# A change to a kernel

A Trainium2 kernel in raw Bass. Each change is traced through the code before it is run; then its result is given, and at the end why.

## The inputs

From the reference program:

~~~python
kernel_name = 'mk_adj_resnorm_d2_adj_r2_6dec98'
~~~

The reference program's inputs, by name, type and shape:

~~~text
x: float32 [32, 256, 384]
adj: float32 [32, 256, 256]
L0_gnn_W_left: float32 [2, 384, 384]
L0_gnn_W_right: float32 [2, 384, 384]
L0_gnn_W_lin: float32 [2, 384, 384]
L0_gnn_b_lin: float32 [2, 384]
L0_gnn_ln_a: float32 [2, 384]
L0_gnn_ln_b: float32 [2, 384]
L1_gnn_Wl: float32 [2, 384, 384]
L1_gnn_bl: float32 [2, 384]
L1_gnn_Ws: float32 [2, 384, 384]
L1_gnn_bs: float32 [2, 384]
L1_gnn_Wr: float32 [2, 384, 384]
L1_gnn_br: float32 [2, 384]
L1_gnn_ln_w: float32 [2, 384]
L1_gnn_ln_b: float32 [2, 384]
~~~

## The kernel

This version passes the check below. Parts that the changes do not touch are left out, as marked.

~~~python
import concourse.bass as bass
from concourse import mybir
from contextlib import ExitStack
F32 = mybir.dt.float32
F32R = mybir.dt.float32r
I8 = mybir.dt.int8
ALU = mybir.AluOpType
ACT = mybir.ActivationFunctionType
AX = mybir.AxisListType
P = 128
B, S, D = 32, 256, 384
ROWS = S // P
KC = D // P
STREAMS = 2
PAIRS = B // STREAMS
LAYERS = 4
VW = D + 2
SCALE = 1.0 / float(D) ** 0.5
GEMM_BANKS = 4
BANK = 512
# ... lines 21 to 59 stand in the diff
        if item[0] in kinds and item not in CARRIED:
            at[item] = n
            n += weight(item[1])
    for item in CARRIED:
        if item[0] in kinds:
            at[item] = n
            n += weight(item[1])
    return at, n
# ... lines 68 to 79 stand in the diff
    ctx = ExitStack()
    with ctx:
        def sb(name, shape, dt=F32):
            return ctx.enter_context(nc.sbuf_tensor(name, shape, dt))
        def ps(name, shape):
# ... lines 85 to 97 stand in the diff
        ln_rows = sb("ln_rows", [P, 2, 2, D])
        ln_cols = sb("ln_cols", [P, 2, 2, KC])
        ident = sb("ident", [P, P])
        from_adj = sb("from_adj", [P, ROWS, S], I8)
        take_side = sb("take_side", [P, ROWS, P], I8)
        exps = sb("exps", [P, 2, 2])
# ... lines 104 to 109 stand in the diff
        work = [arena[:, STREAMS + s, :] for s in per]
        hT = [sb(f"hT{s}", [P, 2, KC, S], F32R) for s in per]
        val = [sb(f"val{s}", [P, 2, ROWS, VW], F32R) for s in per]
        adj = [sb(f"adj{s}", [P, ROWS, S]) for s in per]
        adjT = [sb(f"adjT{s}", [P, ROWS, S]) for s in per]
        sym = [sb(f"sym{s}", [P, ROWS, S]) for s in per]
        x_in = [sb(f"x_in{s}", [P, ROWS, D]) for s in per]
        x_mid = [sb(f"x_mid{s}", [P, ROWS, D]) for s in per]
        small = [sb(f"small{s}", [P, 64]) for s in per]
        junk = sb("junk", [P, ROWS, P])
# ... lines 120 to 129 stand in the diff
            return small[s][:, MV:MV + 4].rearrange("p (r c) -> p r c", c=2)[:, :, 0]
        def variances(s):
            return small[s][:, MV:MV + 4].rearrange("p (r c) -> p r c", c=2)[:, :, 1]
        gemm_ps = [ps(f"gemm_ps{b}", [P, BANK]) for b in range(GEMM_BANKS)]
        turn_ps = ps("turn_ps", [P, 2 * BANK])
        ctx_ps = ps("ctx_ps", [P, ROWS, BANK])
        row_sums = ctx_ps[:, :, D]
        x_loaded = [sem(f"x_loaded{s}") for s in per]
        adj_loaded = [sem(f"adj_loaded{s}") for s in per]
        resid_used = [sem(f"resid_used{s}") for s in per]
# ... lines 140 to 146 stand in the diff
        pool_const = sem("pool_const")
        pool_step = sem("pool_step")
        waited = sem("waited")
# ... lines 150 to 155 stand in the diff
        probs_ready = sem("probs_ready")
        probsT_ready = sem("probsT_ready")
# ... lines 158 to 163 stand in the diff
        var_ready = sem("var_ready")
        pow_done = sem("pow_done")
        rs_ready = sem("rs_ready")
        z_ready = [sem(f"z_ready{r}") for r in range(ROWS)]
        y_ready = [sem(f"y_ready{s}") for s in per]
        y_stored = [sem(f"y_stored{s}") for s in per]
        dve_step = sem("dve_step")
        block = ctx.enter_context(nc.Block())
        def nth(item):
            return 2 * item[1] + item[2]
        def released(engine, i, item):
            k = GEMM_AT[item]
            engine.wait_ge(gemm_free[k % GEMM_BANKS], i * BANK_N + k // GEMM_BANKS + 1)
        def apart(engine):
            engine.sem_inc(waited, 1)
# ... lines 179 to 185 stand in the diff
        @block.sync
        def _(sp):
            def load_x(s, i):
                sp.dma_start(x_in[s][:, :, :], x_d[i, s].rearrange("r p d -> p r d")).then_inc(x_loaded[s], 16)
            def load_adj(s, i):
                a, t = (m[i, s].rearrange("r p j -> p r j") for m in (adj_d, adjT_d))
# ... lines 192 to 211 stand in the diff
                    load_x(s, i)
                for s in per:
                    sp.wait_ge(adj_used[s], 2 * i)
                    load_adj(s, i)
        @block.tensor
        def _(pe):
# ... lines 218 to 230 left out
            def weight(w, k, cols):
# ... lines 232 to 240 left out
            def featured(i, item):
                _, l, s, _ = item
                pe.wait_ge(turn_free, i * TURN_N + TURN_AT[(TURN, l - 1, s, 0)] + 1)
            def project(i, item):
                _, l, s, g = item
                featured(i, item)
                out = bank(i, item)
                for half in range(2):
                    side, o = divmod(2 * g + half, KC)
# ... lines 250 to 262 stand in the diff
            def score_other_side(i, item):
                _, l, s, _ = item
                released(pe, i, (PROJECT, l, s, 2))
                out = bank(i, item)
                for r in range(ROWS):
                    last = product(out[:, tile(r)], [projected(r, k, r) + features(s, k, tile(r)) for k in range(KC)])
                last.then_inc(gemm_filled, 1)
            def score_attention(i, item):
                _, l, s, _ = item
                out = bank(i, item)
                for r in range(ROWS):
                    last = product(out[:, r * S:(r + 1) * S],
                                   [projected(1 - r, k, r) + features(s, k, slice(0, S)) for k in range(KC)])
                last.then_inc(gemm_filled, 1)
            def score_convolution(i, item):
                _, l, s, _ = item
                featured(i, item)
                out = bank(i, item)
                for r in range(ROWS):
                    last = product(out[:, r * S:(r + 1) * S],
                                   [features(s, k, tile(r)) + features(s, k, slice(0, S)) for k in range(KC)])
                last.then_inc(gemm_filled, 1)
            def turn_probs(i, item):
                _, l, s, _ = item
                pe.wait_ge(probs_ready, i * 4 + 2 * (l - 2) + s + 1)
                pe.wait_ge(turn_free, i * TURN_N + TURN_AT[item])
                for b in range(6):
                    last = nc.tensor.transpose(turn_out(b), work[s][:, tile(b)], ident[:, :])
                last.then_inc(turn_filled, 1)
            def turn_out(b):
                return turn_ps[:, b * P:(b + 1) * P]
# ... lines 294 to 307 stand in the diff
            def context(i, item):
                _, l, s, _ = item
                n = nth(item)
# ... lines 311 to 313 left out
                else:
                    pe.wait_ge(turn_free, i * TURN_N + TURN_AT[(TURN_PROBS, l, s, 0)] + 1)
                    released(pe, i, (LEFT, l, s, 1))
                    released(pe, i, (RIGHT, l, s, 1))
                for r in range(ROWS):
# ... lines 319 to 328 left out
                    else:
                        lower, upper, other = (3 * r + b for b in range(3))
                        terms = [pT(lower) + v(val_r, r), pT(upper) + v(val[s], r),
                                 pT(other) + v(val[s] if r == 0 else val_r, 1 - r)]
                    product(ctx_ps[:, r, 0:VW], terms).then_inc(ctx_filled, 1)
            def pair(i, items):
                for item in items:
# ... lines 336 to 342 stand in the diff
                        values(now, item, 3 * l + 2, l)
# ... lines 344 to 350 stand in the diff
                        score_other_side(now, item)
                    elif stage == SCORE:
                        (score_attention if l < 2 else score_convolution)(now, item)
                    elif stage == TURN_PROBS:
                        turn_probs(now, item)
                    elif stage == CONTEXT:
                        context(now, item)
                    elif stage == TURN:
                        turn(now, item)
            pe.wait_ge(pool_const, 1)
            pe.wait_ge(bias_ready, 1)
# ... lines 362 to 371 stand in the diff
                return gemm_ps[k % GEMM_BANKS]
            def split_hi(i, item, dst, width=BANK):
                nc.scalar.copy(dst, product_of(i, item)[:, 0:width]).then_inc(hi_done, 1)
            def turn(i, item):
                _, l, s, _ = item
                hi = hT[s][:, 0, :, :].rearrange("p k r -> p (k r)")
                act.wait_ge(turn_filled, i * TURN_N + TURN_AT[item] + 1)
# ... lines 379 to 390 stand in the diff
                    now = i - 1 if item in CARRIED else i
                    n = nth(item)
                    if stage == PROJECT:
                        split_hi(now, item, proj[:, 0, g * BANK:(g + 1) * BANK])
                    elif stage in (VALUE, LEFT):
                        split_hi(now, item, val[s][:, 0, g, 0:D], D)
                    elif stage == RIGHT:
                        split_hi(now, item, val_r[:, 0, g, 0:D], D)
                    elif stage == SELF:
                        bank = product_of(now, item)
                        nc.scalar.copy(z[s][:, g, :], bank[:, 0:D]).then_inc(gemm_free[GEMM_AT[item] % GEMM_BANKS], 1)
                    elif stage == SCORE and l < 2:
                        released(act, now, item)
                        flat = scores[:, :, :].rearrange("p r j -> p (r j)")
                        nc.scalar.activation(flat, flat, ACT.Exp, scale=SCALE).then_inc(exp_done, 1)
                    elif stage == SCORE:
                        k = GEMM_AT[item]
                        act.wait_ge(max_ready, now * 4 + n - 4 + 1)
                        bank = gemm_ps[k % GEMM_BANKS]
                        for r in range(ROWS):
                            last_exp = nc.scalar.activation(scores[:, r, :], bank[:, r * S:(r + 1) * S],
                                                            ACT.Exp, scale=SCALE, bias=col(s, NMAX + r, 1),
                                                            accum_out=col(s, Z + r, 1))
                        last_exp.then_inc(gemm_free[k % GEMM_BANKS], 1)
                    elif stage == TURN_PROBS:
                        act.wait_ge(turn_filled, now * TURN_N + TURN_AT[item] + 1)
                        nc.scalar.copy(probsT[:, 0, :], turn_ps[:, 0:6 * P]).then_inc(turn_hi, 1)
                    elif stage == NORM and l == 0:
                        act.wait_ge(rs_ready, now * 2 + s + 1)
                        nc.scalar.activation(z[s][:, 0, :], ctx_ps[:, 0, 0:D], ACT.Identity,
# ... lines 421 to 427 stand in the diff
            base = [0, 0]
            def step(ins):
                ins.then_inc(dve_step, 1)
                base[1] += 1
                return ins
            def settle():
                dve.wait_ge(dve_step, base[0] + base[1])
            vec = nc.vector
            step(vec.memset(exps[:, 0, :], 0.5))
            step(vec.memset(exps[:, 1, :], -0.5))
# ... lines 438 to 455 stand in the diff
                vec.tensor_tensor(lo, gemm_ps[k % GEMM_BANKS][:, 0:width], hi, ALU.subtract)\
# ... lines 457 to 479 stand in the diff
                vec.copy_predicated(diag, take_side[:, :, :], other[:, 0:ROWS * P].rearrange("p (a j) -> p a j", j=P))\
                   .then_inc(gemm_free[GEMM_AT[before] % GEMM_BANKS], 1)
                released(dve, i, before)
# ... lines 483 to 488 left out
                hi, lo = probsT[:, 0, 0:4 * P], probsT[:, 1, 0:4 * P]
                vec.tensor_copy(hi, blocks_flat(scores)).then_inc(adjT_used[s], 1)
                dve.wait_ge(adjT_used[s], i * 2 + l + 1)
                vec.tensor_tensor(lo, blocks_flat(scores), hi, ALU.subtract).then_inc(probsT_ready, 1)
            def row_max(i, item):
                _, l, s, _ = item
# ... lines 495 to 499 left out
                dve.wait_ge(gemm_filled, i * GEMM_N + k + 1)
# ... lines 501 to 503 left out
                vec.tensor_scalar(col(s, NMAX), col(s, MAXV), -SCALE, None, ALU.mult).then_inc(max_ready, 1)
            def mask_probs(i, item):
                _, l, s, _ = item
# ... lines 507 to 518 left out
                                  flat_a[:, P:3 * P].rearrange("p (r j) -> p r j", r=ROWS), ALU.mult)\
                   .then_inc(probs_ready, 1)
                settle()
# ... lines 522 to 529 stand in the diff
                for r in range(ROWS):
                    ins = vec.bn_aggr(small[s][:, MV + 2 * r:MV + 2 * r + 2], stats(s, r))
                    if ready is dve_step or r == 0:
# ... lines 533 to 546 stand in the diff
                    if l == 1:
                        last.then_inc(z_ready[r], 1)
                if l == 3:
                    last.then_inc(y_ready[s], 1)
# ... lines 551 to 557 stand in the diff
                                                   ALU.subtract, ALU.mult)
                    if l == 1:
# ... lines 560 to 587 stand in the diff
                settle()
                step(vec.scalar_tensor_tensor(col(s, DEN), col(s, ROOT), (D / (D - 1.0)) ** 0.5, col(s, EPS),
                                              ALU.mult, ALU.add))
                settle()
# ... lines 592 to 610 stand in the diff
                settle()
                step(vec.scalar_tensor_tensor(col(s, EPS), col(s, QSUM), 1e-12, col(s, QSUM), ALU.mult, ALU.mult))
# ... lines 613 to 618 stand in the diff
                if l == 2:
                    for r in range(ROWS):
# ... lines 621 to 628 stand in the diff
                for item in items:
                    stage, l, s, g = item
                    now = i - 1 if item in CARRIED else i
# ... lines 632 to 637 stand in the diff
                        if l == 2 and s == 0 and g == 0:
                            vec.memset(val_r[:, 0, :, D:VW].bitcast(F32), 1.0)
                            vec.memset(val_r[:, 1, :, D:VW].bitcast(F32), 0.0)
                        split_lo(now, item, val_r[:, 0, g, 0:D], val_r[:, 1, g, 0:D], D)
                    elif stage == SCORE:
                        (score_attention if l < 2 else row_max)(now, item)
# ... lines 644 to 661 stand in the diff
        def _(pool):
            gp = nc.gpsimd
            gp.memset(ident[:, :], 0.0).then_inc(pool_step, 1)
            gp.memset(half_sel[:, :], 1.0).then_inc(pool_step, 1)
            gp.memset(pick_f[:, :], 0.0).then_inc(pool_step, 1)
            gp.memset(from_adj[:, :, :], 1.0).then_inc(pool_step, 1)
            gp.memset(take_side[:, :, :], 1.0).then_inc(pool_step, 1)
# ... lines 669 to 673 left out
            gp.affine_select(out=pick_f[:, :], in_=pick_f[:, :], compare_op=ALU.not_equal, fill=1.0, base=0,
                             pattern=[[-1, NBIAS]], channel_multiplier=1).then_inc(pool_step, 1)
# ... lines 676 to 684 left out
            def power(i, item):
                stage, l, s, _ = item
                src, dst, exponent = col(s, VARP), col(s, ROOT), exps[:, 1, :]
                if stage == CONTEXT and l < 2:
                    src, exponent = variances(s), exps[:, 0, :]
                elif stage == CONTEXT:
                    dst = col(s, RS)
                pool.wait_ge(var_ready, i * POW_N + POW_AT[item] + 1)
# ... lines 693 to 704 stand in the diff
                    if stage == SCORE and l == 1:
                        pool.wait_ge(adjT_used[s], 2 * now + 2)
                        apart(pool)
                        for r in range(ROWS):
                            a = adj[s][:, r, r * P:(r + 1) * P]
                            gp.affine_select(out=adjT[s][:, r, 0:P], in_=a, compare_op=ALU.is_gt, fill=0.0, base=0,
                                             pattern=[[-1, P]], channel_multiplier=1)
# ... lines 712 to 717 stand in the diff
WEIGHTS_BY = {(PROJECT, 0): 2, (VALUE, 0): 3, (PROJECT, 1): 5, (VALUE, 1): 6,
              (LEFT, 2): 7, (SELF, 2): 8, (RIGHT, 2): 9, (LEFT, 3): 10, (SELF, 3): 11, (RIGHT, 3): 12}
def kernel(x, adj, L0_gnn_W_left, L0_gnn_W_right, L0_gnn_W_lin, L0_gnn_b_lin, L0_gnn_ln_a, L0_gnn_ln_b,
# ... lines 721 to 752 left out
~~~

## The check

Each version is built for the chip and then run in the instruction-level simulator with its race detector on. The run must end, and the outputs must be finite and agree with the reference within bounds. A version can fail by a data race, a semaphore race, a deadlock, NaN or inf, wrong values, a read of memory that it has not written, or a refusal by the build. The simulator fills memory that was never written with NaN and refuses most reads of bytes that still belong to an earlier tile.

## Change 1, to the kernel above

~~~diff
--- before.py
+++ after.py
@@ -21,39 +21,49 @@
 PROJECT, VALUE, OTHER, SCORE = "project", "value", "score_other_side", "score"
 LEFT, SELF, RIGHT = "value_left", "value_self", "value_right"
 GEMMS = (PROJECT, VALUE, OTHER, SCORE, LEFT, SELF, RIGHT)
-TURN, TURN_PROBS, CONTEXT, MASK, NORM, FINISH = "turn", "turn_probs", "context", "mask", "norm", "finish"
+TURN, TURN_PROBS, CONTEXT, MASK, NORM, STATS, FINISH = "turn", "turn_probs", "context", "mask", "norm", "stats", "finish"
+WEIGHT = "weight"
 def order():
     out = []
     for l in range(LAYERS):
         for s in range(STREAMS):
             other = 1 - s
             due = l - 1 if s == 0 else l
-            context, norm, finish = (CONTEXT, due, other, 0), (NORM, due, other, 0), (FINISH, due, other, 0)
-            turn = (TURN, due % LAYERS - LAYERS if due in (-1, LAYERS - 1) else due, other, 0)
-            ends = [finish] if due % 2 else []
+            context, norm, stats, finish, turn = ((k, due, other, 0) for k in (CONTEXT, NORM, STATS, FINISH, TURN))
+            m0, m1, m2 = ((PROJECT, l, s, g) for g in range(3))
+            (v0, v1), (l0, l1), (s0, s1), (r0, r1) = ([(k, l, s, g) for g in range(ROWS)]
+                                                       for k in (VALUE, LEFT, SELF, RIGHT))
+            others, score, mask, probs = ((k, l, s, 0) for k in (OTHER, SCORE, MASK, TURN_PROBS))
             if l == 0 and s == 0:
-                out += [(TURN, -1, 0, 0), CARRIED[0], (PROJECT, 0, 0, 0), CARRIED[1], (PROJECT, 0, 0, 1),
-                        (PROJECT, 0, 0, 2), CARRIED[2], (VALUE, 0, 0, 0), (TURN, -1, 1, 0), (VALUE, 0, 0, 1),
-                        (OTHER, 0, 0, 0), (SCORE, 0, 0, 0)]
+                context, norm, stats, finish = CARRIED
+                out += [(TURN, -1, 0, 0), context, m0, norm, m1, v0, stats, m2, finish, (TURN, -1, 1, 0), v1, others, score]
             elif l < 2 and due == 1:
-                out += [(PROJECT, l, s, 0), (PROJECT, l, s, 1), context, (PROJECT, l, s, 2), norm, (VALUE, l, s, 0),
-                        finish, (VALUE, l, s, 1), (OTHER, l, s, 0), turn, (SCORE, l, s, 0)]
+                out += [m0, m1, v0, context, m2, norm, v1, stats, finish, others, turn, score]
             elif l < 2:
-                out += [(PROJECT, l, s, 0), (PROJECT, l, s, 1), context, (PROJECT, l, s, 2), norm, (VALUE, l, s, 0),
-                        (VALUE, l, s, 1), turn, (OTHER, l, s, 0), (SCORE, l, s, 0)]
+                out += [m0, m1, v0, context, m2, norm, v1, turn, others, score]
             elif due == 1:
-                out += [(SCORE, l, s, 0), (MASK, l, s, 0), (LEFT, l, s, 0), context, (LEFT, l, s, 1), norm,
-                        (SELF, l, s, 0), (TURN_PROBS, l, s, 0), finish, (SELF, l, s, 1), (RIGHT, l, s, 0),
-                        (RIGHT, l, s, 1), turn, (CONTEXT, l, s, 0)]
+                out += [score, mask, l0, context, l1, norm, s0, stats, finish, probs, s1, r0, r1, turn, (CONTEXT, l, s, 0)]
+            elif due == 3:
+                out += [score, mask, context, l0, norm, l1, s0, probs, stats, s1, r0, finish, r1]
+            elif s == 0:
+                out += [score, mask, context, l0, norm, l1, s0, probs, s1, turn, r0, r1]
             else:
-                early = l == 2 and s == 1
-                out += [(SCORE, l, s, 0), (MASK, l, s, 0)] + ([] if early else [context])
-                out += [(LEFT, l, s, 0), norm, (LEFT, l, s, 1), (SELF, l, s, 0), (TURN_PROBS, l, s, 0), (SELF, l, s, 1)]
-                out += ends if due == 3 else [turn]
-                out += [(RIGHT, l, s, 0), (RIGHT, l, s, 1)]
+                out += [score, mask, l0, norm, l1, s0, probs, s1, turn, r0, r1]
     return out
-CARRIED = [(CONTEXT, LAYERS - 1, 1, 0), (NORM, LAYERS - 1, 1, 0), (FINISH, LAYERS - 1, 1, 0)]
+CARRIED = [(k, LAYERS - 1, 1, 0) for k in (CONTEXT, NORM, STATS, FINISH)]
 ORDER = order()
+NW = 12
+CHUNKS = NW * KC
+AHEAD = 2 * KC
+def first_order():
+    chunks = list(range(AHEAD, CHUNKS))
+    out = []
+    for item in ORDER:
+        if item not in CARRIED:
+            out.append(item)
+            if chunks:
+                out.append((WEIGHT, chunks.pop(0), 0, 0))
+    return out
 def ordinals(kinds, weight=lambda layer: 1):
     at, n = {}, 0
     for item in ORDER:
@@ -68,12 +78,19 @@
 GEMM_AT, GEMM_N = ordinals(GEMMS)
 HI_AT, HI_N = ordinals((PROJECT, VALUE, LEFT, RIGHT))
 TURN_AT, TURN_N = ordinals((TURN, TURN_PROBS))
-POW_AT, POW_N = ordinals((CONTEXT, FINISH))
-STEPS = {(SCORE, 0): 2, (SCORE, 1): 1, (SCORE, 2): 3, (SCORE, 3): 1, (MASK, 2): 3, (MASK, 3): 3,
-         (CONTEXT, 0): 4, (CONTEXT, 1): 4, (CONTEXT, 2): 6, (CONTEXT, 3): 6,
-         (NORM, 0): 2, (NORM, 1): 9, (NORM, 3): 10}
-DVE_STEPS = sum(STEPS.get(item[:2], 0) for item in ORDER)
-CARRIED_STEPS = sum(STEPS.get(item[:2], 0) for item in CARRIED)
+POW_AT, POW_N = ordinals((CONTEXT, STATS))
+SELF_AT, SELF_N = ordinals((SELF,))
+TURN_HI_AT, TURN_HI_N = {}, 0
+for _item in ORDER:
+    if _item[0] == TURN_PROBS or _item[0] == TURN and _item[1] in (-1, 1):
+        TURN_HI_AT[_item] = TURN_HI_N
+        TURN_HI_N += 1
+STEPS = {(PROJECT, 0): 1, (SCORE, 0): 1, (SCORE, 1): 1, (SCORE, 2): 3, (SCORE, 3): 1, (MASK, 2): 3, (MASK, 3): 3,
+         (CONTEXT, 0): 5, (CONTEXT, 1): 4, (CONTEXT, 2): 6, (CONTEXT, 3): 8,
+         (NORM, 0): 2, (NORM, 1): 5, (NORM, 3): 4, (STATS, 1): 4, (STATS, 3): 4}
+def steps(items):
+    return sum(STEPS.get(item[:2], 0) for item in items if item[0] != PROJECT or item[3] == 0)
+DVE_STEPS, CARRIED_STEPS = steps(ORDER), steps(CARRIED)
 assert GEMM_N % GEMM_BANKS == 0
 BANK_N = GEMM_N // GEMM_BANKS
 def build(nc, x_d, adj_d, adjT_d, w_d, bias_d, lncol_d, lnrow_d, out_d):
@@ -85,13 +102,11 @@
             return ctx.enter_context(nc.psum_tensor(name, shape, F32))
         def sem(name):
             return ctx.enter_context(nc.semaphore(name))
-        NW = 12
         w_hi = sb("w_hi", [P, NW, KC, D], F32R)
         w_lo = sb("w_lo", [P, NW, KC, D], F32R)
         NBIAS = 8
-        bias_f = sb("bias_f", [2 * NBIAS, D])
         bias_pair = sb("bias_pair", [2 * NBIAS, D], F32R)
-        bias_neg = sb("bias_neg", [2 * NBIAS, D], F32R)
+        self_rows = sb("self_rows", [P, 2, D])
         pick = sb("pick", [2 * NBIAS, NBIAS, P], F32R)
         pick_f = sb("pick_f", [2 * NBIAS, NBIAS])
         half_sel = sb("half_sel", [2 * NBIAS, 1])
@@ -104,6 +119,8 @@
         proj = sb("proj", [P, 2, 6 * S + 8], F32R)
         scores = sb("scores", [P, ROWS, S])
         probsT = sb("probsT", [P, 2, 6 * P], F32R)
+        bias_f = scores[:, :, :].rearrange("p r j -> p (r j)")[0:2 * NBIAS, 0:D]
+        bias_neg = proj[0:2 * NBIAS, 0, 0:D]
         per = range(STREAMS)
         arena = sb("arena", [P, 2 * STREAMS, ROWS * D])
         z = [arena[:, s, :].rearrange("p (r d) -> p r d", r=ROWS) for s in per]
@@ -120,10 +137,10 @@
         val_r = proj[:, :, 0:ROWS * VW].rearrange("p h (r v) -> p h r v", r=ROWS)
         def col(s, first, n=ROWS):
             return small[s][:, first:first + n]
-        STATS, MV, ROOT, RS, NB, EPS, DEN = 0, 12, 16, 18, 20, 22, 24
-        ADIAG, PDIAG, Z, NMAX, MAXV, QSUM, VARP = 26, 28, 30, 32, 34, 36, 38
+        BN, MV, ROOT, RS, NB, EPS, DEN = 0, 12, 16, 18, 20, 22, 24
+        ADIAG, PDIAG, Z, NMAX, MAXV, QSUM, VARP, NMEAN = 26, 28, 30, 32, 34, 36, 38, 40
         def stats(s, r):
-            return small[s][:, STATS + 6 * r:STATS + 6 * r + 6]
+            return small[s][:, BN + 6 * r:BN + 6 * r + 6]
         def mean(s, r):
             return small[s][:, MV + 2 * r:MV + 2 * r + 1]
         def means(s):
@@ -140,7 +157,12 @@
         adj_used = [sem(f"adj_used{s}") for s in per]
         adjT_used = [sem(f"adjT_used{s}") for s in per]
         tri_ready = [sem(f"tri_ready{s}") for s in per]
-        w_loaded = [sem(f"w_loaded{i}") for i in range(2)]
+        slots = [arena[:, n // 2, (n % 2) * D:(n % 2 + 1) * D] for n in range(8)] \
+            + [x_mid[n // 2][:, n % 2, :] for n in range(4)]
+        ring = len(slots) - 8
+        def slot(n):
+            return (n, 0) if n < 8 else (8 + (n - 8) % ring, (n - 8) // ring)
+        w_loaded = [sem(f"w_loaded{i}") for i in range(len(slots))]
         w_hi_done = sem("w_hi_done")
         w_ready = sem("w_ready")
         const_loaded = sem("const_loaded")
@@ -150,6 +172,7 @@
         bias_ready = sem("bias_ready")
         gemm_filled = sem("gemm_filled")
         gemm_free = [sem(f"gemm_free{b}") for b in range(GEMM_BANKS)]
+        self_ready = sem("self_ready")
         hi_done = sem("hi_done")
         max_ready = sem("max_ready")
         exp_done = sem("exp_done")
@@ -158,6 +181,7 @@
         turn_filled = sem("turn_filled")
         turn_hi = sem("turn_hi")
         relu_done = sem("relu_done")
+        chunk_hi_done = sem("chunk_hi_done")
         turn_free = sem("turn_free")
         ctx_filled = sem("ctx_filled")
         ctx_free = [sem(f"ctx_free{r}") for r in range(ROWS)]
@@ -179,7 +203,7 @@
         def plain(layer):
             return layer in (-1, 1)
         def run(engine, pair):
-            pair(0, [item for item in ORDER if item not in CARRIED])
+            pair(0, first_order())
             with engine.Fori(1, PAIRS) as i:
                 pair(i, ORDER)
             pair(PAIRS, CARRIED)
@@ -192,20 +216,28 @@
                 sp.dma_start(adj[s][:, :, :], a).then_inc(adj_loaded[s], 16)
                 sp.dma_start(adjT[s][:, :, :], t).then_inc(adj_loaded[s], 16)
                 sp.dma_start(sym[s][:, :, :], t).then_inc(adj_loaded[s], 16)
-            for s in per:
-                load_x(s, 0)
-            sp.dma_start(bias_f[0:NBIAS, :], bias_d).then_inc(const_loaded, 16)
-            sp.dma_start(bias_f[NBIAS:2 * NBIAS, :], bias_d).then_inc(const_loaded, 16)
+            def load_chunk(n):
+                at, use = slot(n)
+                if use:
+                    sp.wait_ge(w_ready, n - ring + 1)
+                sp.dma_start(slots[at], w_d[n // KC, (n % KC) * P:(n % KC + 1) * P, :]).then_inc(w_loaded[at], 16)
+            load_x(0, 0)
+            for n in range(AHEAD):
+                load_chunk(n)
+            sp.dma_start(bias_f[0:NBIAS], bias_d).then_inc(const_loaded, 16)
+            sp.dma_start(bias_f[NBIAS:2 * NBIAS], bias_d).then_inc(const_loaded, 16)
+            for n in range(AHEAD, 8):
+                load_chunk(n)
+            load_x(1, 0)
+            load_adj(0, 0)
             sp.dma_start(ln_cols[:, :, :, :], lncol_d).then_inc(const_loaded, 16)
             sp.dma_start(ln_rows[:, :, :, :], lnrow_d.partition_broadcast(P)).then_inc(const_loaded, 16)
-            for w in range(NW):
-                if w >= 2:
-                    sp.wait_ge(w_ready, w - 1)
-                stage = arena[:, 2 * (w % 2):2 * (w % 2) + 2, :].rearrange("p a n -> p (a n)")[:, 0:KC * D]
-                sp.dma_start(stage.rearrange("p (k d) -> p k d", k=KC),
-                             w_d[w].rearrange("(k p) d -> p k d", p=P)).then_inc(w_loaded[w % 2], 16)
-            for s in per:
-                load_adj(s, 0)
+            sp.dma_start(self_rows[:, :, :], bias_d[3:7:3, :].partition_broadcast(P)).then_inc(const_loaded, 16)
+            for n in range(8, 12):
+                load_chunk(n)
+            load_adj(1, 0)
+            for n in range(12, CHUNKS):
+                load_chunk(n)
             with sp.Fori(1, PAIRS) as i:
                 for s in per:
                     sp.wait_ge(resid_used[s], i)
@@ -250,13 +282,13 @@
                     last = product(out[:, half * S:(half + 1) * S],
                                    [weight(3 * l + side, k, tile(o)) + features(s, k, slice(0, S)) for k in range(KC)])
                 last.then_inc(gemm_filled, 1)
-            def values(i, item, w, bias):
+            def values(i, item, w, bias=None):
                 _, l, s, r = item
                 featured(i, item)
                 out = bank(i, item)
                 product(out[:, 0:D],
                         [features(s, k, tile(r)) + weight(w, k, slice(0, D)) for k in range(KC)]
-                        + [(pick[:, bias, :], bias_pair[:, :])]).then_inc(gemm_filled, 1)
+                        + ([] if bias is None else [(pick[:, bias, :], bias_pair[:, :])])).then_inc(gemm_filled, 1)
             def projected(side, k, r):
                 at = slice((side * KC + k) * S + r * P, (side * KC + k) * S + (r + 1) * P)
                 return proj[:, 0, at], proj[:, 1, at]
@@ -294,14 +326,13 @@
             def turn(i, item):
                 _, l, s, _ = item
                 src = {-1: x_in, 0: z, 1: x_mid, 2: z}[l][s]
+                pe.wait_ge(turn_free, i * TURN_N + TURN_AT[item])
                 if l == -1:
                     pe.wait_ge(x_loaded[s], 16 * (i + 1))
-                else:
-                    for r in range(ROWS):
+                for r in range(ROWS):
+                    if l >= 0:
                         pe.wait_ge(z_ready[r], i * 6 + 2 * l + s + 1)
-                pe.wait_ge(turn_free, i * TURN_N + TURN_AT[item])
-                for c in range(KC):
-                    for r in range(ROWS):
+                    for c in range(KC):
                         last = nc.tensor.transpose(turn_ps[:, c * S + r * P:c * S + (r + 1) * P],
                                                    src[:, r, tile(c)], ident[:, :])
                 last.then_inc(turn_filled, 1)
@@ -336,7 +367,7 @@
                     stage, l, s, g = item
                     now = i - 1 if item in CARRIED else i
                     if (stage, l) in WEIGHTS_BY and s == 0 and g == 0:
-                        pe.wait_ge(w_ready, WEIGHTS_BY[(stage, l)])
+                        pe.wait_ge(w_ready, KC * WEIGHTS_BY[(stage, l)])
                     if stage == PROJECT:
                         project(now, item)
                     elif stage == VALUE:
@@ -344,7 +375,7 @@
                     elif stage == LEFT:
                         values(now, item, 3 * l, 3 * l - 4)
                     elif stage == SELF:
-                        values(now, item, 3 * l + 1, 3 * l - 3)
+                        values(now, item, 3 * l + 1)
                     elif stage == RIGHT:
                         values(now, item, 3 * l + 2, 3 * l - 2)
                     elif stage == OTHER:
@@ -362,10 +393,10 @@
             run(pe, pair)
         @block.scalar
         def _(act):
-            for w in range(NW):
-                stage = arena[:, 2 * (w % 2):2 * (w % 2) + 2, :].rearrange("p a n -> p (a n)")[:, 0:KC * D]
-                act.wait_ge(w_loaded[w % 2], 16 * (w // 2 + 1))
-                nc.scalar.copy(w_hi[:, w, :, :].rearrange("p k d -> p (k d)"), stage).then_inc(w_hi_done, 1)
+            def chunk_hi(n):
+                at, use = slot(n)
+                act.wait_ge(w_loaded[at], 16 * (use + 1))
+                nc.scalar.copy(w_hi[:, n // KC, n % KC, :], slots[at]).then_inc(w_hi_done, 1)
             def product_of(i, item):
                 k = GEMM_AT[item]
                 act.wait_ge(gemm_filled, i * GEMM_N + k + 1)
@@ -379,12 +410,15 @@
                 if plain(l):
                     nc.scalar.copy(hi, turn_ps[:, 0:KC * S]).then_inc(turn_hi, 1)
                 else:
-                    for c in range(KC):
-                        nc.scalar.activation(work[s][:, c * S:(c + 1) * S], turn_ps[:, c * S:(c + 1) * S],
-                                             ACT.Relu, scale=ln_cols[:, l // 2, 0, c:c + 1],
-                                             bias=ln_cols[:, l // 2, 1, c:c + 1]).then_inc(relu_done, 1)
-                    act.wait_ge(relu_done, KC * (i * 4 + 2 * (l // 2) + s + 1))
-                    nc.scalar.copy(hi, work[s]).then_inc(turn_hi, 1)
+                    before = KC * (i * 4 + 2 * (l // 2) + s)
+                    for c in range(KC + 1):
+                        if c < KC:
+                            nc.scalar.activation(work[s][:, c * S:(c + 1) * S], turn_ps[:, c * S:(c + 1) * S],
+                                                 ACT.Relu, scale=ln_cols[:, l // 2, 0, c:c + 1],
+                                                 bias=ln_cols[:, l // 2, 1, c:c + 1]).then_inc(relu_done, 1)
+                        if c:
+                            act.wait_ge(relu_done, before + c)
+                            nc.scalar.copy(hi[:, (c - 1) * S:c * S], work[s][:, (c - 1) * S:c * S]).then_inc(chunk_hi_done, 1)
             def pair(i, items):
                 for item in items:
                     stage, l, s, g = item
@@ -421,7 +455,11 @@
                                              scale=col(s, RS, 1), bias=col(s, NB, 1)).then_inc(z_ready[0], 1)
                     elif stage == TURN:
                         turn(now, item)
-            act.wait_ge(const_loaded, 64)
+                    elif stage == WEIGHT:
+                        chunk_hi(l)
+            for n in range(AHEAD):
+                chunk_hi(n)
+            act.wait_ge(const_loaded, 80)
             run(act, pair)
         @block.vector
         def _(dve):
@@ -438,18 +476,19 @@
             for s in per:
                 vec.memset(val[s][:, 0, :, D:VW].bitcast(F32), 1.0)
                 vec.memset(val[s][:, 1, :, D:VW].bitcast(F32), 0.0)
-            dve.wait_ge(const_loaded, 64)
-            step(vec.tensor_scalar(bias_neg[:, :], bias_f[:, :], -1.0, None, ALU.mult))
+            dve.wait_ge(const_loaded, 80)
+            step(vec.tensor_scalar(bias_neg, bias_f, -1.0, None, ALU.mult))
             dve.wait_ge(pool_const, 1)
             settle()
             vec.tensor_copy(pick[:, :, :], pick_f[:, :].unsqueeze(2).to_broadcast([2 * NBIAS, NBIAS, P]))
-            vec.scalar_tensor_tensor(bias_pair[:, :], bias_neg[:, :], half_sel[:, :], bias_f[:, :],
+            vec.scalar_tensor_tensor(bias_pair[:, :], bias_neg, half_sel[:, :], bias_f,
                                      ALU.mult, ALU.add).then_inc(bias_ready, 1)
-            for w in range(NW):
-                stage = arena[:, 2 * (w % 2):2 * (w % 2) + 2, :].rearrange("p a n -> p (a n)")[:, 0:KC * D]
-                dve.wait_ge(w_hi_done, w + 1)
-                vec.tensor_tensor(w_lo[:, w, :, :].rearrange("p k d -> p (k d)"), stage,
-                                  w_hi[:, w, :, :].rearrange("p k d -> p (k d)"), ALU.subtract).then_inc(w_ready, 1)
+            def chunk_lo(n):
+                dve.wait_ge(w_hi_done, n + 1)
+                vec.tensor_tensor(w_lo[:, n // KC, n % KC, :], slots[slot(n)[0]], w_hi[:, n // KC, n % KC, :],
+                                  ALU.subtract).then_inc(w_ready, 1)
+            for n in range(AHEAD):
+                chunk_lo(n)
             def split_lo(i, item, hi, lo, width=BANK):
                 k = GEMM_AT[item]
                 dve.wait_ge(hi_done, i * HI_N + HI_AT[item] + 1)
@@ -457,23 +496,29 @@
                    .then_inc(gemm_free[k % GEMM_BANKS], 1)
             def turn(i, item):
                 _, l, s, _ = item
-                dve.wait_ge(turn_hi, i * TURN_N + TURN_AT[item] + 1)
                 hi = hT[s][:, 0, :, :].rearrange("p k r -> p (k r)")
                 lo = hT[s][:, 1, :, :].rearrange("p k r -> p (k r)")
-                whole = turn_ps[:, 0:KC * S] if plain(l) else work[s]
-                vec.tensor_tensor(lo, whole, hi, ALU.subtract).then_inc(turn_free, 1)
+                if plain(l):
+                    dve.wait_ge(turn_hi, i * TURN_HI_N + TURN_HI_AT[item] + 1)
+                    vec.tensor_tensor(lo, turn_ps[:, 0:KC * S], hi, ALU.subtract).then_inc(turn_free, 1)
+                else:
+                    for c in range(KC):
+                        at = slice(c * S, (c + 1) * S)
+                        dve.wait_ge(chunk_hi_done, KC * (i * 4 + 2 * (l // 2) + s) + c + 1)
+                        last = vec.tensor_tensor(lo[:, at], work[s][:, at], hi[:, at], ALU.subtract)
+                    last.then_inc(turn_free, 1)
             def blocks_flat(t):
                 return t.rearrange("p r j -> p (r j)")
+            def symmetric_mask(i, s):
+                dve.wait_ge(adj_loaded[s], 48 * (i + 1))
+                apart(dve)
+                step(vec.copy_predicated(blocks_flat(sym[s]), blocks_flat(from_adj), blocks_flat(adj[s])))
             def score_attention(i, item):
                 _, l, s, _ = item
                 n = nth(item)
                 k = GEMM_AT[item]
                 before = (OTHER, l, s, 0)
                 other, own = gemm_ps[GEMM_AT[before] % GEMM_BANKS], gemm_ps[k % GEMM_BANKS]
-                if l == 0:
-                    dve.wait_ge(adj_loaded[s], 48 * (i + 1))
-                    apart(dve)
-                    step(vec.copy_predicated(blocks_flat(sym[s]), blocks_flat(from_adj), blocks_flat(adj[s])))
                 dve.wait_ge(gemm_filled, i * GEMM_N + k + 1)
                 apart(dve)
                 diag = own[:, :].rearrange("p (a j) -> p a j", j=P)[:, 0:4:3, :]
@@ -522,8 +567,10 @@
                 vec.tensor_tensor(col(s, PDIAG), col(s, PDIAG), col(s, ADIAG), ALU.mult).then_inc(adj_used[s], 1)
                 dve.wait_ge(adj_used[s], i * 2 + l - 1)
                 step(vec.scalar_tensor_tensor(col(s, QSUM), col(s, Z), 1e-10, col(s, PDIAG), ALU.mult, ALU.add))
-            def mean_var(s, src, ready=dve_step):
-                for r in range(ROWS):
+            def mean_var(s, src, ready=dve_step, filled=None):
+                for r in range(ROWS):
+                    if filled is not None:
+                        dve.wait_ge(ctx_filled, filled + r)
                     step(vec.bn_stats(stats(s, r), src(r)))
                 settle()
                 apart(dve)
@@ -533,14 +580,18 @@
                         step(ins)
                     else:
                         ins.then_inc(ready, 1)
-            def outer_stats(s):
+            def outer_stats(i, item):
+                _, l, s, _ = item
+                if l == 1:
+                    dve.wait_ge(resid_used[s], i + 1)
+                settle()
                 mean_var(s, lambda r: z[s][:, r, :])
                 settle()
                 vec.tensor_scalar(col(s, VARP), variances(s), 1e-5, None, ALU.add).then_inc(var_ready, 1)
             def finish(i, item):
                 _, l, s, _ = item
                 dst = x_mid[s] if l == 1 else z[s]
-                dve.wait_ge(pow_done, i * POW_N + POW_AT[item] + 1)
+                dve.wait_ge(pow_done, i * POW_N + POW_AT[(STATS, l, s, 0)] + 1)
                 for r in range(ROWS):
                     last = vec.tensor_scalar(dst[:, r, :], z[s][:, r, :], mean(s, r), col(s, ROOT + r, 1),
                                              ALU.subtract, ALU.mult)
@@ -551,7 +602,7 @@
             def context_read(i, item):
                 for r in range(ROWS):
                     dve.wait_ge(ctx_free[r], i * 6 + nth(item) - 1)
-            def relu_residual(i, item, resid, src):
+            def centre(i, item, src):
                 _, l, s, _ = item
                 for r in range(ROWS):
                     ins = vec.scalar_tensor_tensor(z[s][:, r, :], src(r), mean(s, r), ln_rows[:, l // 2, 0, :],
@@ -560,28 +611,32 @@
                         ins.then_inc(ctx_free[r], 1)
                     else:
                         step(ins)
+            def relu_residual(i, item, resid):
+                _, l, s, _ = item
                 if l == 1:
                     context_read(i, item)
                 settle()
                 for r in range(ROWS):
                     step(vec.scalar_tensor_tensor(z[s][:, r, :], z[s][:, r, :], col(s, RS + r, 1), ln_rows[:, l // 2, 1, :],
                                                   ALU.mult, ALU.add))
-                settle()
-                for r in range(ROWS):
+                for r in range(ROWS):
+                    dve.wait_ge(dve_step, base[0] + base[1] - (ROWS - 1))
                     ins = vec.scalar_tensor_tensor(z[s][:, r, :], z[s][:, r, :], 0.0, resid[:, r, :],
                                                    ALU.max, ALU.add)
                     if l == 1 and r == ROWS - 1:
                         ins.then_inc(resid_used[s], 1)
                     else:
                         step(ins)
-                if l == 1:
-                    dve.wait_ge(resid_used[s], i + 1)
-                settle()
             def context_attention(i, item):
                 _, l, s, _ = item
-                dve.wait_ge(ctx_filled, i * 16 + 2 * nth(item) + 2)
-                mean_var(s, lambda r: ctx_ps[:, r, 0:D], var_ready)
+                mean_var(s, lambda r: ctx_ps[:, r, 0:D], var_ready, i * 16 + 2 * nth(item) + 1)
                 step(vec.tensor_scalar(col(s, EPS), row_sums, 1e-3, 1e-13, ALU.mult, ALU.add))
+                dve.wait_ge(var_ready, i * POW_N + POW_AT[item] + 1)
+                settle()
+                if l == 0:
+                    step(vec.tensor_scalar(col(s, NMEAN), means(s), -1.0, None, ALU.mult))
+                else:
+                    centre(i, item, lambda r: ctx_ps[:, r, 0:D])
             def norm_attention(i, item):
                 _, l, s, _ = item
                 dve.wait_ge(pow_done, i * POW_N + POW_AT[(CONTEXT, l, s, 0)] + 1)
@@ -592,19 +647,19 @@
                 step(vec.reciprocal(col(s, RS), col(s, DEN)))
                 settle()
                 if l == 0:
-                    vec.scalar_tensor_tensor(col(s, NB), means(s), -1.0, col(s, RS), ALU.mult, ALU.mult)\
+                    vec.tensor_tensor(col(s, NB), col(s, NMEAN), col(s, RS), ALU.mult)\
                        .then_inc(rs_ready, 1)
                     vec.tensor_scalar(z[s][:, 1, :], ctx_ps[:, 1, 0:D], mean(s, 1), col(s, RS + 1, 1),
                                       ALU.subtract, ALU.mult).then_inc(z_ready[1], 1)
                 else:
-                    relu_residual(i, item, x_in[s], lambda r: ctx_ps[:, r, 0:D])
-                    outer_stats(s)
+                    relu_residual(i, item, x_in[s])
             def context_convolution(i, item):
                 _, l, s, _ = item
-                dve.wait_ge(ctx_filled, i * 16 + 2 * nth(item) + 2)
-                step(vec.tensor_tensor(col(s, QSUM), row_sums, col(s, QSUM), ALU.add))
-                for r in range(ROWS):
-                    released(dve, i, (SELF, l, s, r))
+                for r in range(ROWS):
+                    dve.wait_ge(self_ready, i * SELF_N + SELF_AT[(SELF, l, s, r)] + 1)
+                    dve.wait_ge(ctx_filled, i * 16 + 2 * nth(item) + 1 + r)
+                    if r == ROWS - 1:
+                        step(vec.tensor_tensor(col(s, QSUM), row_sums, col(s, QSUM), ALU.add))
                     vec.scalar_tensor_tensor(z[s][:, r, :], z[s][:, r, :], col(s, PDIAG + r, 1),
                                              ctx_ps[:, r, 0:D], ALU.mult, ALU.add).then_inc(ctx_free[r], 1)
                 context_read(i, item)
@@ -613,6 +668,8 @@
                 mean_var(s, lambda r: z[s][:, r, :])
                 settle()
                 vec.tensor_tensor(col(s, VARP), variances(s), col(s, EPS), ALU.add).then_inc(var_ready, 1)
+                if l == 3:
+                    centre(i, item, lambda r: z[s][:, r, :])
             def norm_convolution(i, item):
                 _, l, s, _ = item
                 dve.wait_ge(pow_done, i * POW_N + POW_AT[(CONTEXT, l, s, 0)] + 1)
@@ -621,8 +678,7 @@
                         vec.tensor_scalar(z[s][:, r, :], z[s][:, r, :], mean(s, r), col(s, RS + r, 1),
                                           ALU.subtract, ALU.mult).then_inc(z_ready[r], 1)
                 else:
-                    relu_residual(i, item, x_mid[s], lambda r: z[s][:, r, :])
-                    outer_stats(s)
+                    relu_residual(i, item, x_mid[s])
             def pair(i, items):
                 base[0] = start + i * DVE_STEPS - (CARRIED_STEPS if CARRIED[0] in items else 0)
                 base[1] = 0
@@ -632,6 +688,8 @@
                     if stage == PROJECT:
                         at = slice(g * BANK, (g + 1) * BANK)
                         split_lo(now, item, proj[:, 0, at], proj[:, 1, at])
+                        if l == 0 and g == 0:
+                            symmetric_mask(now, s)
                     elif stage in (VALUE, LEFT):
                         split_lo(now, item, val[s][:, 0, g, 0:D], val[s][:, 1, g, 0:D], D)
                     elif stage == RIGHT:
@@ -644,18 +702,22 @@
                     elif stage == MASK:
                         mask_probs(now, item)
                     elif stage == TURN_PROBS:
-                        dve.wait_ge(turn_hi, now * TURN_N + TURN_AT[item] + 1)
+                        dve.wait_ge(turn_hi, now * TURN_HI_N + TURN_HI_AT[item] + 1)
                         vec.tensor_tensor(probsT[:, 1, :], turn_ps[:, 0:6 * P], probsT[:, 0, :], ALU.subtract)\
                            .then_inc(turn_free, 1)
                     elif stage == CONTEXT:
                         (context_attention if l < 2 else context_convolution)(now, item)
                     elif stage == NORM:
                         (norm_attention if l < 2 else norm_convolution)(now, item)
+                    elif stage == STATS:
+                        outer_stats(now, item)
                     elif stage == FINISH:
                         finish(now, item)
                     elif stage == TURN:
                         turn(now, item)
-                assert base[1] == sum(STEPS.get(item[:2], 0) for item in items)
+                    elif stage == WEIGHT:
+                        chunk_lo(l)
+                assert base[1] == steps(items)
             start = base[1]
             run(dve, pair)
         @block.gpsimd
@@ -693,12 +755,16 @@
                 gp.tensor_tensor(dst, src, exponent, ALU.pow).then_inc(pow_done, 1)
             def pair(i, items):
                 for item in items:
-                    stage, l, s, _ = item
+                    stage, l, s, g = item
                     now = i - 1 if item in CARRIED else i
                     if stage == CONTEXT and l == 0 and CARRIED[0] in items:
                         pool.wait_ge(y_stored[s], 16 * i)
-                    if stage in (CONTEXT, FINISH):
+                    if stage in (CONTEXT, STATS):
                         power(now, item)
+                    if stage == SELF:
+                        released(pool, now, item)
+                        gp.tensor_tensor(z[s][:, g, :], z[s][:, g, :], self_rows[:, l - 2, :],
+                                         ALU.add).then_inc(self_ready, 1)
                     if stage == FINISH and l == 3:
                         pool.wait_ge(y_ready[s], now + 1)
                         gp.dma_start(out_d[now, s].rearrange("r p d -> p r d"), z[s][:, :, :]).then_inc(y_stored[s], 16)
@@ -712,6 +778,7 @@
                             tri = gp.affine_select(out=adjT[s][:, r, P:S], in_=a, compare_op=ALU.is_gt, fill=0.0,
                                                    base=0, pattern=[[1, P]], channel_multiplier=-1)
                         tri.then_inc(tri_ready[s], 1)
+            pool.wait_ge(const_loaded, 80)
             run(pool, pair)
             for s in per:
                 pool.wait_ge(y_stored[s], 16 * PAIRS)
~~~

### Trace

1. Hunks in order.
 - `order()`: adds STATS, moves v0 ahead of context, and `first_order` adds 30 WEIGHT items to pair 0.
 - Ordinals: POW_AT over CONTEXT and STATS; new SELF_AT, TURN_HI_AT; STEPS retotalled.
 - Buffers: `bias_f` becomes a view of `scores`, `bias_neg` of `proj`; `self_rows` is new, as are twelve weight slots in `arena` and `x_mid`, and column NMEAN.
 - Semaphores: 12 `w_loaded`, `self_ready`, `chunk_hi_done`.
 - SP: chunked weight loads, reordered constants.
 - PE: SELF loses its bias term, `turn` waits per row, w_ready counts times KC.
 - ACT: chunk copies, chunked Relu and copy, const_loaded 80.
 - DVE: chunk_lo, chunked turn, earlier symmetric mask, `centre` and `outer_stats` split out, per-row context waits.
 - Pool: adds `self_rows` into z.

2. Order. For l=0, s=0 the non-carried items are TURN, m0, m1, v0, m2, TURN, v1, others, score: 9. The next two halves have 10 each, so m0 of l=1, s=1 is index 29. Each half holds 7 GEMMs, 56 in all, divisible by 4, so the assert holds. CONTEXT(2,0) ends the l=2, s=0 list and is rightly absent from l=2, s=1. CARRIED is assigned before `ORDER = order()` runs.

3. Weight supply. Chunks 0..5 precede the pair; chunk 6+k follows item k. PROJECT 0 needs w_ready 6: met. VALUE 0 at index 3 needs 9: chunk 8 follows index 2. PROJECT 1 at index 19 needs 15: chunk 14 follows index 8. VALUE 1 needs 18, reached at index 11. RIGHT 3 needs 36, reached after index 29. PE skips WEIGHT items, so it never waits for a later one of its own.

4. Can the slot ring deadlock or overwrite? Chunk 12 uses slot 8 again and SP waits `n - ring + 1` = 9, meaning chunk 8 is finished by DVE, at index 2; ACT wants chunk 12 at index 6. Chunk 35 waits for 32, index 25. For chunk 12 `use` is 1 and ACT waits 32. One DMA is in flight per semaphore. The loads of x and adj that the early items need stand before chunk 12, unblocked.

5. Do slots collide with working data? Slots 4,5 are work[0], converted before the pair. Slots 6,7 are work[1], converted by index 1. z[0] and z[1] hold chunks 0..3. x_mid holds chunks 8..35, the last converted at index 29; FINISH(1,0), the first writer, comes later in that half on DVE, after its `w_hi_done` wait covers ACT's reads. No collision.

6. Aliases. `bias_f` is read on DVE before any write of `scores`, and const_loaded 80 matches five DMAs of 16. `bias_neg` in `proj` is overwritten by ACT at m0 only after gemm_filled, and PE first passes `pe.wait_ge(bias_ready, 1)`, incremented by the reader. `bias_d[3:7:3]` gives rows 3 and 6, the old `3 * l - 3` for l=2,3. Two removed [.,384] tensors cost what self_rows adds, 3072 bytes.

7. Step counts. CONTEXT 0: two bn_stats, one stepped bn_aggr, EPS, NMEAN = 5. CONTEXT 1: 4, since centre increments ctx_free. CONTEXT 2: QSUM, EPS, four of mean_var = 6; CONTEXT 3 adds two of centre = 8. NORM 1: DEN, reciprocal, two, one = 5; NORM 3: 4; STATS: 4. `steps` counts PROJECT only for g=0, and only (PROJECT,0) is listed. The assert closes.

8. Split normalization. Does `centre` read a mean not yet landed? For l<2 the second bn_aggr increments var_ready, and DVE waits `POW_AT[item] + 1` and settles; for l=3 `settle()` precedes VARP. The Trainium skill says VectorE's drain does not make a same-engine read after write safe, so these waits matter and are there. In relu_residual the wait of base minus 1 at r=0 needs the first row's step; at r=1, after one more step, it needs the second row's. `outer_stats` waits resid_used and settles. NB reads NMEAN behind two settles.

9. Turn. Relu chunk c adds one to relu_done; the copy of c-1 waits before+c. For i=0, l=2, s=1, before is 9, the last wait 12, and DVE's last chunk_hi_done wait is also 12. turn_hi now rises only for plain turns and TURN_PROBS, exactly TURN_HI_AT's members. PE waits for turn_free before any transpose, so no reader shares the two banks of turn_ps; rows may then start separately on z_ready[r].

10. Pool and SELF. ACT's copy raises gemm_free; Pool waits with `released`, adds, and raises self_ready; DVE waits SELF_AT+1 before touching z. Pool reads and writes SBUF only. `pool.wait_ge(const_loaded, 80)` covers self_rows. Can Pool's in-order blocking close a cycle? Its SELF wait depends on PE and ACT at that position of ORDER, and STATS or FINISH on DVE work at theirs; no wait points forward. y_stored is still waited before CONTEXT 0's power, hence before z is rewritten at NORM 0.

11. Per-row context. DVE reads bank r=0 once ctx_filled shows row 0 while PE writes r=1's separate bank. A suspicion: at r=1 `row_sums` also reads row 0's column, after row 0's stt has raised ctx_free[0]. May PE overwrite it? The next CONTEXT in PE order follows a TURN_PROBS or several GEMMs: after CONTEXT(2,0) come TURN_PROBS(2,1), with its `probs_ready` wait, and after CONTEXT(3,1) come l=0's seven GEMMs, whose OTHER waits for DVE's release of m2. Both signals come from later DVE instructions, so the read precedes the write.

12. Reordered aliases. val_r shares proj: in l=3, s=0 the RIGHT products follow CONTEXT(2,1) on PE, and ACT writes only after gemm_filled. Carried CONTEXT precedes m0. probsT is rewritten after turn_filled or gemm_filled of a later PE item each time.

13. Symmetric mask. It moves from SCORE to m0, still behind adj_loaded 48(i+1). SP reloads after adj_used 2i, reached at MASK 3 of the previous pair, before m0. The lines that read `sym` in score_attention are left out; the mask is now earlier, with its step still counted, so later settles include it.

14. Forecast. No fault was found. The riskiest new access is the late row_sums read after ctx_free[0]; it closes on `pe.wait_ge(probs_ready, ...)` and on the releases of DVE ahead of the next CONTEXT. Residual doubt lies in left-out lines of PE's context and of score_attention. A pass is expected.

Verdict before the run: it passes the check (chance of passing: 78 in 100).

### Result

The version passed the check.

## Why change 1 passed

A near version failed with a data race:

~~~text
RaceCondition: Single-core race (core 0)
READ(small0) without proper synchronization with prior op WRITE(small0) which is DVE instruction #47, but this READ is only synchronized with DVE instructions through #46.
Prior Instruction I-3195 : DVE BNStatsAggregate out=[dt.float32@small0_set+12:[[64, 128], [1, 2]]] in=[dt.float32@small0_set:[[64, 128], [1, 6]]]  update:S[dve_step]++1
[cut]
~~~

From that version to this one:

~~~diff
--- before.py
+++ after.py
@@ -87,5 +87,5 @@
         TURN_HI_N += 1
 STEPS = {(PROJECT, 0): 1, (SCORE, 0): 1, (SCORE, 1): 1, (SCORE, 2): 3, (SCORE, 3): 1, (MASK, 2): 3, (MASK, 3): 3,
-         (CONTEXT, 0): 5, (CONTEXT, 1): 5, (CONTEXT, 2): 6, (CONTEXT, 3): 8,
+         (CONTEXT, 0): 5, (CONTEXT, 1): 4, (CONTEXT, 2): 6, (CONTEXT, 3): 8,
          (NORM, 0): 2, (NORM, 1): 5, (NORM, 3): 4, (STATS, 1): 4, (STATS, 3): 4}
 def steps(items):
@@ -632,7 +632,9 @@
                 mean_var(s, lambda r: ctx_ps[:, r, 0:D], var_ready, i * 16 + 2 * nth(item) + 1)
                 step(vec.tensor_scalar(col(s, EPS), row_sums, 1e-3, 1e-13, ALU.mult, ALU.add))
-                step(vec.tensor_scalar(col(s, NMEAN), means(s), -1.0, None, ALU.mult))
-                if l == 1:
-                    dve.wait_ge(var_ready, i * POW_N + POW_AT[item] + 1)
+                dve.wait_ge(var_ready, i * POW_N + POW_AT[item] + 1)
+                settle()
+                if l == 0:
+                    step(vec.tensor_scalar(col(s, NMEAN), means(s), -1.0, None, ALU.mult))
+                else:
                     centre(i, item, lambda r: ctx_ps[:, r, 0:D])
             def norm_attention(i, item):
~~~

The easiest place to break is the new `NMEAN` in `context_attention`. It reads `means(s)`, whose two values are written by two `bn_aggr` instructions with different semaphores. In `mean_var`, called with `var_ready`, the row 0 aggregate goes through `step(ins)` to `dve_step`, and the row 1 aggregate does `ins.then_inc(ready, 1)`.

A reader on VectorE needs a wait that comes after both. `dve.wait_ge(var_ready, i * POW_N + POW_AT[item] + 1)` and the following `settle()` each come after both aggregates, before either `NMEAN` or `centre` reads.

The near version issued `NMEAN` with no wait, and for l == 1 waited on `var_ready` only, without `settle()`. Its message names the row 0 aggregate: output at small0 + 12, which is `MV`, with update `S[dve_step]++1`, instruction #47, while the reader is synchronised only through #46. The message cuts off the reader; it is likely `NMEAN` of CONTEXT (0, 0).

The rule is that program order on VectorE does not order a read after a write. The message shows the checker applying it, and the Trainium skill's VectorE page states it for the chip.

The trace in hindsight. The forecast was right. Step 8 decided it: it pairs the `var_ready` wait with the settle before the mean is read, and the near version's `NMEAN` had neither.

One false count stands in step 8: "NB reads NMEAN behind two settles". There are three: before `DEN`, after `DEN` and after the reciprocal. Nothing depends on it.

Step 14 ranks the late `row_sums` read as riskiest, but the near run failed at the means. The reasoning of step 11 for `row_sums` holds on the printed order.

Steps 13 and 14 admit left-out lines of `score_attention` and of PE's context; the pass settles these doubts for the simulator only.

To carry over. When an instruction that reads several results of one VectorE helper is added or moved, find which semaphore each producer increments, and check that a wait before the read covers the last of them.
